# Graph neural network with GINE, multi-head attention and gated recurrent message passing

A Trainium2 kernel in raw Bass, and a series of changes to it. Each change is traced through the code, then its result is given.

Edges are processed in 62 groups of `K = 13` tiles of 128, and in the attention layers `issue` gathers source rows into three `gb` buffers while `chain(g)` and `products(g - 1)` run interleaved as generators, switching at each `yield`. `chain` computes a segmented running maximum and the softmax numerators, passing small results between Vector and Tensor through PSUM banks 6 and 7. `products` multiplies gathered rows by one-hot matrices made on the Scalar engine, writes PSUM banks 0 to 5, and `add` rescales and accumulates them into `acc4` and `accD` on Vector. Every instruction passed to `did` raises its engine's semaphore by one, and the returned token (semaphore, count) is what another engine waits on. The `bank` list keeps, for each PSUM bank, a token recorded once its contents have been read.

## The inputs

The reference program's inputs, by name, type and shape:

~~~text
x: float32 [3125, 64]
src: int32 [103125]
dst: int32 [103125]
edge_attr_16: float32 [103125, 16]
edge_type_16: int32 [103125]
edge_type_4: int32 [103125]
edge_weight1: float32 [103125, 1]
L0_gnn_We: float32 [16, 64]
L0_gnn_be: float32 [64]
L0_gnn_W1: float32 [64, 64]
L0_gnn_b1: float32 [64]
L0_gnn_W2: float32 [64, 64]
L0_gnn_b2: float32 [64]
L1_gnn_We1: float32 [64, 128]
L1_gnn_as_e1: float32 [8, 16]
L1_gnn_ad_e1: float32 [8, 16]
L1_gnn_b_e1: float32 [128]
L1_gnn_bn1_g: float32 [128]
L1_gnn_bn1_b: float32 [128]
L1_gnn_We2: float32 [128, 256]
L1_gnn_as_e2: float32 [8, 32]
L1_gnn_ad_e2: float32 [8, 32]
L1_gnn_b_e2: float32 [32]
L1_gnn_Wd1: float32 [32, 128]
L1_gnn_as_d1: float32 [8, 16]
L1_gnn_ad_d1: float32 [8, 16]
L1_gnn_b_d1: float32 [128]
L1_gnn_bn2_g: float32 [128]
L1_gnn_bn2_b: float32 [128]
L1_gnn_Wd2: float32 [128, 512]
L1_gnn_as_d2: float32 [8, 64]
L1_gnn_ad_d2: float32 [8, 64]
L1_gnn_b_d2: float32 [64]
L2_gnn_W: float32 [4, 64, 64]
L2_gnn_b: float32 [4, 64]
L2_gnn_w_ih: float32 [192, 64]
L2_gnn_w_hh: float32 [192, 64]
L2_gnn_b_ih: float32 [192]
L2_gnn_b_hh: float32 [192]
L3_gnn_weight: float32 [16, 64, 64]
~~~

## The kernel

This version passes the check below. Parts that the changes do not touch are left out, as marked.

~~~python
from contextlib import ExitStack
import concourse.bass as bass
from concourse import mybir
ALU = mybir.AluOpType
ACT = mybir.ActivationFunctionType
AX = mybir.AxisListType.X
F32 = mybir.dt.float32
I32 = mybir.dt.int32
N, E, D = 3125, 103125, 64
NB = 25
NP = NB * 128
ACW = NP + 128
NT = 806
NTP = 812
SP, SL = 116, 896
K = 13
NG = NT // K
BIG = 1.0e30
CH = [(c, min(512, N - c)) for c in range(0, N, 512)]
CHP = [(c, min(512, NP - c)) for c in range(0, NP, 512)]
class Engine:
    def __init__(self, eng, sem):
        self.e, self.sem, self.n, self.seen = eng, sem, 0, {}
    def wait(self, *tokens):
        for t in tokens:
            if t is None:
                continue
            s, v = t
            if self.seen.get(s.name, 0) < v:
                self.seen[s.name] = v
                self.e.wait_ge(s, v)
    def did(self, ins):
        self.n += 1
        ins.then_inc(self.sem, 1)
        return (self.sem, self.n)
    @property
    def last(self):
        return (self.sem, self.n) if self.n else None
def build(nc, I, out):
    with ExitStack() as ctx:
        ctx.enter_context(nc.allow_non_contiguous_dma(reason="bias columns"))
        def sb(name, shape, dt=F32):
            return ctx.enter_context(nc.sbuf_tensor(name, shape, dt))
        def sem(name):
            return ctx.enter_context(nc.semaphore(name))
        V = Engine(nc.vector, sem("s_dve"))
        A = Engine(nc.scalar, sem("s_act"))
        T = Engine(nc.tensor, sem("s_pe"))
        G = Engine(nc.gpsimd, sem("s_pool"))
        S = Engine(nc.sync, sem("s_sync"))
        ps = [ctx.enter_context(nc.psum_tensor(f"ps{i}", [128, 512], F32)) for i in range(8)]
# ... lines 52 to 54 left out
            def __init__(self, name):
                nsem[0] += 1
                self.sem, self.n = sem(f"d_{name}"), 0
            def start(self, q, dst, src, after=()):
                q.wait(*after)
                q.e.dma_start(dst, src).then_inc(self.sem, 16)
                self.n += 16
                return self.all
            @property
            def all(self):
                return (self.sem, self.n)
        def dram(name, shape, dt=F32):
            return nc.dram_tensor(name, shape, dt).ap()
# ... lines 68 to 82 left out
        ACC = sb("ACC", [128, 8 * SL + 8 * NTP])
# ... lines 84 to 91 left out
        R = 8 * K
# ... lines 93 to 124 left out
        for i, (a, b) in enumerate(((0, 403), (403, NT))):
            T.did(nc.tensor.matmul(ps[i][:, 0:b - a], ones[0:1, 0:128], brow[:, a:b], start=True, stop=True))
        V.wait(T.last)
        for i, (a, b) in enumerate(((0, 403), (403, NT))):
# ... lines 129 to 145 left out
        for k in range(2):
            T.did(nc.tensor.transpose(ps[2][0:8, SP * k:SP * (k + 1)], cb[:, 8 * k:8 * k + 8], ident[0:SP, 0:SP]))
        V.wait(T.last)
        V.did(nc.vector.tensor_copy(frow[:, 0:2, :].rearrange("h a p -> h (a p)"), ps[2][0:8, 0:2 * SP]))
        bank[2] = V.last
        def rv(x):
            return x[:, ::-1]
        def scan(dst, src, back, init):
            V.wait(V.last)
            if back:
                V.did(nc.vector.tensor_tensor_scan(out=rv(dst), data0=rv(ne[:, :]), data1=rv(src), initial=init,
                                                   op0=ALU.mult, op1=ALU.add))
            else:
                V.did(nc.vector.tensor_tensor_scan(out=dst, data0=ns[:, :], data1=src, initial=init,
                                                   op0=ALU.mult, op1=ALU.add))
        def carry(ends, back):
# ... lines 162 to 165 left out
            T.wait(V.last, bank[5], bank[6])
            T.did(nc.tensor.transpose(ps[5][0:1, 0:SP], cmp_, ident[0:SP, 0:SP]))
            V.wait(T.last)
            V.did(nc.vector.tensor_copy(er, ps[5][0:1, 0:SP]))
            V.did(nc.vector.memset(cr[:, SP - 1:SP] if back else cr[:, 0:1], 0.0))
            V.wait(V.last)
            if back:
                V.did(nc.vector.tensor_tensor_scan(out=rv(cr[:, 0:SP - 1]), data0=rv(frow[0:1, 1, 1:SP]),
                                                   data1=rv(er[:, 1:SP]), initial=0.0, op0=ALU.mult, op1=ALU.add))
            else:
                V.did(nc.vector.tensor_tensor_scan(out=cr[:, 1:SP], data0=frow[0:1, 0, 0:SP - 1],
                                                   data1=er[:, 0:SP - 1], initial=0.0, op0=ALU.mult, op1=ALU.add))
            T.wait(V.last)
            T.did(nc.tensor.transpose(ps[6][0:SP, 0:1], cr, ident[0:1, 0:1]))
            V.wait(T.last)
            V.did(nc.vector.tensor_copy(res, ps[6][0:SP, 0:1]))
            bank[5] = bank[6] = V.last
            return res
        def reduce_back(src, a, b):
            scan(a, src, False, 0.0)
            scan(a, src, False, carry(a[:, SL - 1:SL], False))
            V.wait(V.last)
            V.did(nc.vector.tensor_tensor(out=b, in0=a, in1=ne[:, :], op=ALU.mult))
            V.wait(V.last)
            V.did(nc.vector.tensor_tensor(out=a, in0=a, in1=b, op=ALU.subtract))
            scan(b, a, True, 0.0)
            scan(b, a, True, carry(b[:, 0:1], True))
        ws = arena[0:SP, 8000:8000 + SL]
        srcS = arena[0:SP, 4000:4000 + SL].bitcast(I32)
# ... lines 195 to 202 left out
        V.wait(V.last)
        V.did(nc.vector.tensor_scalar(sb_, sb_, 1.0, None, ALU.max))
        V.wait(V.last)
        V.did(nc.vector.reciprocal(sb_, sb_))
# ... lines 207 to 209 left out
        V.did(nc.vector.tensor_scalar(ws, ws, 1.0, None, ALU.add))
        wv = wsT[:, :].rearrange("p (q c) -> p c q", c=7)
        for c0, m in ((0, 4), (4, 3)):
            k = c0 // 4
            T.wait(V.last, bank[k])
            for c in range(c0, c0 + m):
                T.did(nc.tensor.transpose(ps[k][:, SP * (c - c0):SP * (c - c0) + SP], ws[:, 128 * c:128 * c + 128],
                                          ident[0:SP, 0:SP]))
            V.wait(T.last)
            V.did(nc.vector.tensor_copy(wv[:, c0:c0 + m, :], ps[k][:, 0:SP * m].rearrange("p (c q) -> p c q", q=SP)))
            bank[k] = V.last
        drow = Dma("trow")
# ... lines 222 to 228 left out
        for o in (cont, whole):
            V.wait(V.last)
            V.did(nc.vector.tensor_scalar(o, o, -1.0, BIG, ALU.add, ALU.mult))
        def to_T(dst):
            for b0 in range(0, NB, 4):
                nb = min(4, NB - b0)
                k = (b0 // 4) % 4
                T.wait(V.last, t_const, bank[k])
                for b in range(b0, b0 + nb):
                    T.did(nc.tensor.transpose(ps[k][0:D, 128 * (b - b0):128 * (b - b0) + 128], xn[:, b, :],
                                              ident[:, :]))
                V.wait(T.last, bank[k])
                V.did(nc.vector.tensor_copy(dst[0:D, 128 * b0:128 * (b0 + nb)], ps[k][0:D, 0:128 * nb]))
                bank[k] = V.last
        def layernorm():
            sq = arena[:, 0:NB * D].rearrange("p (b f) -> p b f", f=D)
            mu, var, rs = small[:, 0:NB], small[:, 32:32 + NB], small[:, 64:64 + NB]
            def br(a):
                return a.unsqueeze(2).to_broadcast([128, NB, D])
            V.wait(V.last)
            V.did(nc.vector.tensor_reduce(out=mu, in_=xn[:, :, :], axis=AX, op=ALU.add))
# ... lines 250 to 265 left out
        def add_transposed(src):
            for b0 in range(0, NB, 8):
                nb = min(8, NB - b0)
                k = (b0 // 8) % 4
                T.wait(V.last, t_const, bank[k])
                for b in range(b0, b0 + nb):
                    T.did(nc.tensor.transpose(ps[k][:, D * (b - b0):D * (b - b0) + D], src[0:D, 128 * b:128 * b + 128],
                                              ident[0:D, 0:D]))
                V.wait(T.last)
                V.did(nc.vector.tensor_tensor(out=xn[:, b0:b0 + nb, :], in0=xn[:, b0:b0 + nb, :],
                                              in1=ps[k][:, 0:D * nb].rearrange("p (b f) -> p b f", f=D), op=ALU.add))
                bank[k] = V.last
        def gather_pass(name, table, idx, F, ready, message=None, FA=64, edge=None, pre=None):
# ... lines 279 to 292 left out
            def adds(parts):
                for t0, m, k, done in parts:
                    V.wait(done)
                    for i in range(m):
                        r = nc.vector.value_load(dstT[0:1, t0 + i:t0 + i + 1], min_val=0, max_val=N)
                        a = acc[0:FA, bass.ds(r, 128)]
                        V.wait(V.last)
                        V.did(nc.vector.tensor_tensor(out=a, in0=a, in1=ps[k][0:FA, 128 * i:128 * i + 128],
                                                      op=ALU.add))
                    bank[k] = V.last
            parts = []
            for g in range(NG):
# ... lines 305 to 313 left out
                t_oh = V.did(nc.vector.tensor_tensor(
                    out=oh[b], in0=iota[:, :].unsqueeze(1).to_broadcast([128, K, 128]),
                    in1=rel[:, g * K:(g + 1) * K].unsqueeze(2).to_broadcast([128, K, 128]), op=ALU.is_equal))
                msg, t_msg = message(g, b, gb[b], arrived, o1)
                T.wait(t_oh, t_msg)
                late, parts = parts, []
                for c, (k0, m) in enumerate(chunks):
                    bk = used[0] % 6
                    used[0] += 1
                    if c == 2:
                        adds(late)
                    T.wait(bank[bk])
                    for i in range(m):
                        T.did(nc.tensor.matmul(ps[bk][0:FA, 128 * i:128 * i + 128],
                                               msg[:, k0 + i, :], oh[b][:, k0 + i, :], start=True, stop=True))
                    parts.append((g * K + k0, m, bk, T.last))
                free_g[b] = free_o[b] = T.last
            adds(parts)
        def plain(g, b, gb, arrived, o1):
            return gb, arrived
# ... lines 334 to 336 left out
        dw.start(S, We[0:16, :], I["L0_gnn_We"][:, :])
        dw.start(S, We[16:17, :], I["L0_gnn_be"].unsqueeze(0))
        dw.start(S, W1, I["L0_gnn_W1"][:, :])
        dw.start(S, W2, I["L0_gnn_W2"][:, :])
        dw.start(S, b1, I["L0_gnn_b1"].unsqueeze(1))
        dw.start(S, b2, I["L0_gnn_b2"].unsqueeze(0))
        V.wait(dl.all)
        V.did(nc.vector.tensor_copy(acc[0:D, 0:NP], xT[0:D, :]))
# ... lines 345 to 355 left out
        def gine(g, b, gb, arrived, o1):
# ... lines 357 to 359 left out
            for k in range(K):
                T.did(nc.tensor.matmul(ps[6 + k // 8][:, 64 * (k % 8):64 * (k % 8) + 64],
                                       ea[b][:, 128 * k:128 * k + 128], We, start=True, stop=True))
            st["ea"][b] = T.last
            V.wait(T.last, arrived, st["m"][b])
# ... lines 365 to 380 left out
        V.wait(V.last)
        V.did(nc.vector.tensor_tensor_scan(out=cum, data0=onz, data1=deg, initial=0.0, op0=ALU.mult, op1=ALU.add))
        V.wait(V.last)
        V.did(nc.vector.tensor_tensor(out=cum, in0=cum, in1=deg, op=ALU.subtract))
        T.wait(V.last, bank[7])
        for b in range(NB):
            T.did(nc.tensor.matmul(ps[7][:, b:b + 1], cum[:, 128 * b:128 * b + 128], onz[:, 0:1],
                                   start=True, stop=True))
        V.wait(T.last)
        V.did(nc.vector.tensor_copy(start[:, :], ps[7][:, 0:NB]))
        bank[7] = V.last
        for i, (c, w) in enumerate(CHP):
            k = i % 2
            T.wait(bank[k], V.last)
            T.did(nc.tensor.matmul(ps[k][0:D, 0:w], W1, acc[0:D, c:c + w], start=True, stop=True))
            A.wait(T.last)
            bank[k] = A.did(nc.scalar.activation(xT[0:D, c:c + w], ps[k][0:D, 0:w], ACT.Gelu, bias=b1))
        for b0 in range(0, NB, 8):
# ... lines 399 to 401 left out
            for b in range(b0, b0 + nb):
                o = ps[k][:, D * (b - b0):D * (b - b0) + D]
                T.did(nc.tensor.matmul(o, xT[0:D, 128 * b:128 * b + 128], W2, start=True, stop=False))
                T.did(nc.tensor.matmul(o, ones[0:1, 0:128], b2, start=False, stop=True))
            V.wait(T.last)
            bank[k] = V.did(nc.vector.tensor_tensor(out=xn[:, b0:b0 + nb, :], in0=xn[:, b0:b0 + nb, :],
# ... lines 408 to 411 left out
        def gat(name, kin, C, W_in, as_in, ad_in, dst):
            HC = 8 * C
            RW = HC + 8
            na = HC // 128
            w = wl[0:kin, 0:HC]
            av, dv = wl[:, 512:512 + HC], wl[:, 1024:1024 + HC]
# ... lines 418 to 430 left out
            for b in range(NB):
                j = b % 4
                T.wait(V.last if b == 0 else None, A.last if b == 0 else None, d.all, bank[j])
                T.did(nc.tensor.matmul(ps[j][:, 0:HC], xT[0:kin, 128 * b:128 * b + 128], w, start=True, stop=True))
                A.wait(T.last, wr[j])
                ta = A.did(nc.scalar.activation(hb[j][:, 8:RW], ps[j][:, 0:HC], ACT.Copy))
                bank[j] = ta
                V.wait(ta, wr[j])
                for k, vec in ((0, av), (1, dv)):
                    V.wait(V.last)
                    V.did(nc.vector.tensor_tensor(out=pr[j], in0=hb[j][:, 8:RW], in1=vec, op=ALU.mult))
                    V.wait(V.last)
                    V.did(nc.vector.tensor_reduce(out=sdn[:, b, :] if k else hb[j][:, 0:8],
                                                  in_=pr[j].rearrange("p (h c) -> p h c", h=8),
                                                  axis=AX, op=ALU.add))
                wr[j] = dt[j].start(S, ht[128 * b:128 * b + 128, :], hb[j], after=(ta, V.last))
            dt[0].start(S, dtb.rearrange("(b p) h -> p b h", p=128), sdn[:, :, :])
            G.wait(*[x.all for x in dt], dz.all, V.last)
# ... lines 449 to 465 left out
            for h in range(8):
                V.did(nc.vector.tensor_tensor_scan(out=ed[:, :, h], data0=ns[:, :], data1=ed[:, :, h],
                                                   initial=ini[:, h:h + 1], op0=ALU.mult, op1=ALU.add))
            UT = ACC[:, 8 * SL:8 * SL + 8 * NTP]
            stv = UT.rearrange("p (q c h) -> p c h q", c=7, h=8)
            sdt_d = dram(name + "_sdt", (128, 8 * NTP))
            n = 0
            for h in range(8):
                for c0, m in ((0, 4), (4, 3)):
                    k = n % 4
                    T.wait(bank[k], V.last)
                    for c in range(c0, c0 + m):
                        T.did(nc.tensor.transpose(ps[k][:, SP * (c - c0):SP * (c - c0) + SP],
                                                  ed[:, 128 * c:128 * c + 128, h], ident[0:SP, 0:SP]))
                    o, i = stv[:, c0:c0 + m, h, :], ps[k][:, 0:SP * m].rearrange("p (c q) -> p c q", q=SP)
                    if n % 2:
                        A.wait(T.last, t_ed.all)
                        bank[k] = A.did(nc.scalar.activation(o, i, ACT.Copy))
                    else:
                        V.wait(T.last)
                        bank[k] = V.did(nc.vector.tensor_copy(o, i))
                    n += 1
            t_sd = Dma(name + "_sdw")
            t_sd.start(S, sdt_d, UT, after=(A.last, V.last))
            V.wait(t_sd.all, T.last)
            V.did(nc.vector.memset(ACC[:, 0:na * ACW], 0.0))
            V.did(nc.vector.memset(accD[:, :], 0.0))
            V.did(nc.vector.memset(cf[:, :, :], -BIG))
            V.did(nc.vector.memset(nsx[:, :, 128:129], 0.0))
            sg = [sem(f"g{j}_{name}") for j in range(3)]
            sl_ = [sem(f"l{j}_{name}") for j in range(2)]
            gb = [pool[:, j * K * RW:(j + 1) * K * RW].rearrange("p (k f) -> p k f", f=RW) for j in range(3)]
            o0 = 3 * K * RW
            oh = pool[:, o0:o0 + K * 128].rearrange("p (k f) -> p k f", f=128)
            t_oh = [None] * K
            free_g = [None] * 3
            free_l = [None, None]
            last_add = [V.last]
            rdy = {}
            S.wait(t_sd.all)
            A.wait(V.last)
            def onehot(g, k, used):
                A.wait(used)
                A.did(nc.scalar.activation(oh[:, k, :], iota[:, :], ACT.Abs, scale=-1.0,
                                           bias=rel[:, g * K + k:g * K + k + 1]))
                A.wait(A.last)
                t_oh[k] = A.did(nc.scalar.activation(oh[:, k, :], oh[:, k, :], ACT.Relu, scale=-1.0,
                                                     bias=onec[:, 0:1]))
            def issue(g):
                b, b3 = g % 2, g % 3
                G.wait(free_g[b3])
                for k in range(K):
                    t = g * K + k
                    nc.gpsimd.indirect_dma_start(
                        out=gb[b3][:, k, :], out_offset=None, in_=ht,
                        in_offset=bass.IndirectOffsetOnAxis(ap=srcT[:, t:t + 1], axis=0)).then_inc(sg[b3], 16)
                S.wait(free_l[b])
                S.e.dma_start(dr[:, b, :], I["dstR"][g, :, :]).then_inc(sl_[b], 16)
                S.e.dma_start(sdl[:, b, :], sdt_d[:, R * g:R * g + R]).then_inc(sl_[b], 16)
            def chain(g):
                b, b3 = g % 2, g % 3
                arrived = (sg[b3], 16 * K * (g // 3 + 1))
                loaded = (sl_[b], 32 * (g // 2 + 1))
                V.wait(loaded)
                V.did(nc.vector.tensor_tensor(out=nsx[:, b, 0:128], in0=dr[:, b, 1:129], in1=dr[:, b, 0:128],
                                              op=ALU.is_equal))
                V.did(nc.vector.tensor_tensor(out=eqf[:, b, :], in0=dr[:, b, 1:129],
                                              in1=dr[:, b, 0:1].to_broadcast([R, 128]), op=ALU.is_equal))
                V.wait(V.last)
                V.did(nc.vector.tensor_scalar(pnx[:, b, :], nsx[:, b, 0:128], -1.0, BIG, ALU.add, ALU.mult))
                V.did(nc.vector.tensor_scalar(eqf[:, b, :], eqf[:, b, :], -1.0, BIG, ALU.add, ALU.mult))
                yield
                sv = gb[b3][:, :, 0:8]
                e2 = et[:, b, :]
                e3 = e2.rearrange("p (k h) -> p k h", h=8)
                V.wait(arrived)
                V.did(nc.vector.tensor_tensor(out=e3, in0=sv, in1=sdl[:, b, :].rearrange("p (k h) -> p k h", h=8),
                                              op=ALU.add))
                free_l[b] = V.last
                V.wait(V.last)
                V.did(nc.vector.scalar_tensor_tensor(out=e2, in0=e2, scalar=0.2, in1=e2, op0=ALU.mult, op1=ALU.max))
                T.wait(V.last, bank[6])
                tk = T.did(nc.tensor.transpose(ps[6][0:R, 0:128], e2, ident[:, :]))
                yield
                fw, t1, ml = fwx[:, 0, :], fwx[:, 1, :], fwx[:, 2, :]
                nef = nsx[:, b, 1:129]
                V.wait(tk)
                tv = V.did(nc.vector.tensor_tensor_scan(out=fw, data0=pnx[:, b, :], data1=ps[6][0:R, 0:128], initial=-BIG,
                                                   op0=ALU.add, op1=ALU.max))
                bank[6] = tv
                yield
                V.wait(tv)
                tv = V.did(nc.vector.tensor_tensor(out=t1, in0=fw, in1=nef, op=ALU.mult))
                V.did(nc.vector.tensor_scalar(lm[:, 0:8], hmask, fw[:, 127:128], None, ALU.mult))
                yield
                V.wait(tv)
                V.did(nc.vector.tensor_tensor(out=t1, in0=fw, in1=t1, op=ALU.subtract))
                V.wait(V.last)
                tv = V.did(nc.vector.tensor_tensor_scan(out=rv(ml), data0=rv(nef), data1=rv(t1), initial=0.0,
                                                   op0=ALU.mult, op1=ALU.add))
                yield
                V.wait(tv)
                V.did(nc.vector.tensor_scalar(lm[:, 8:16], hmask, ml[:, 0:1], None, ALU.mult))
                T.wait(V.last, bank[7])
                for j in range(2):
                    tk = T.did(nc.tensor.matmul(ps[7][0:8, 16 * j:16 * j + K], lm[:, 8 * j:8 * j + 8], kmask,
                                           start=True, stop=True))
                yield
                c0, c1 = cf[:, b, :], cf[:, 1 - b, :]
                r0 = rrow[:, :]
                V.wait(tk)
                V.did(nc.vector.tensor_copy(c0[:, 0:1], c1[:, K:K + 1]))
                V.did(nc.vector.tensor_tensor_scan(out=c0[:, 1:K + 1], data0=whole[:, g * K:g * K + K],
                                                   data1=ps[7][0:8, 0:K], initial=c1[:, K:K + 1],
                                                   op0=ALU.add, op1=ALU.max))
                V.wait(V.last)
                V.did(nc.vector.tensor_tensor(out=r0, in0=c0[:, 0:K], in1=cont[:, g * K:g * K + K], op=ALU.add))
                V.wait(V.last)
                tv = V.did(nc.vector.tensor_tensor(out=r0, in0=r0, in1=ps[7][0:8, 16:16 + K], op=ALU.max))
                T.wait(tv)
                tk = T.did(nc.tensor.matmul(ps[7][0:R, 64:64 + K], hmT, c0[:, 0:K], start=True, stop=True))
                yield
                V.wait(tv)
                V.did(nc.vector.tensor_tensor(out=r0, in0=c0[:, 0:K], in1=r0, op=ALU.subtract))
                V.wait(V.last)
                V.did(nc.vector.tensor_scalar(r0, r0, 0.0, None, ALU.min))
                gxb = gxs[:, b, :]
                A.wait(V.last)
                ta = A.did(nc.scalar.activation(gxb, r0, ACT.Exp))
                yield
                T.wait(ta)
                for i in range(na):
                    tk = T.did(nc.tensor.matmul(ps[7][:, 128 + 16 * i:128 + 16 * i + K], hx[C][:, 128 * i:128 * i + 128],
                                           gxb, start=True, stop=True))
                yield
                V.wait(tk)
                V.did(nc.vector.scalar_tensor_tensor(out=junk[:, :], in0=ps[7][0:R, 64:64 + K], scalar=1.0, in1=kmask,
                                                     op0=ALU.mult, op1=ALU.mult, accum_out=cfc[:, 0:1]))
                V.did(nc.vector.tensor_copy(
                    gex[:, b, 0:na, :],
                    ps[7][:, 128:128 + 16 * na].rearrange("p (i k) -> p i k", k=16)[:, :, 0:K]))
                bank[7] = V.last
                V.wait(V.last)
                V.did(nc.vector.scalar_tensor_tensor(out=ml, in0=eqf[:, b, :], scalar=cfc[:, 0:1], in1=ml,
                                                     op0=ALU.add, op1=ALU.max))
                T.wait(V.last, bank[6])
                tk = T.did(nc.tensor.transpose(ps[6][:, 0:R], ml, ident[0:R, 0:R]))
                yield
                V.wait(tk)
                V.did(nc.vector.tensor_tensor(out=e2, in0=e2, in1=ps[6][:, 0:R], op=ALU.subtract))
                bank[6] = V.last
                A.wait(V.last)
                ta = A.did(nc.scalar.activation(e2, e2, ACT.Exp))
                yield
                V.wait(ta)
                tv = V.did(nc.vector.tensor_tensor(out=sv, in0=e3, in1=wsT[:, g * K:g * K + K].unsqueeze(2)
                                              .to_broadcast([128, K, 8]), op=ALU.mult))
                yield
                V.wait(tv)
                gv = gb[b3][:, :, 8:RW].rearrange("p k (h c) -> p k h c", h=8)
                V.did(nc.vector.tensor_tensor(out=gv, in0=gv, in1=sv.unsqueeze(3).to_broadcast([128, K, 8, C]),
                                              op=ALU.mult))
                rdy[g] = V.last
                yield
            def add(t, b, k, fb, db, do, done):
                r = nc.vector.value_load(dstT[0:1, t:t + 1], min_val=0, max_val=N)
                a1 = acc4[:, 0:na, bass.ds(r, 1)]
                d1 = accD[:, bass.ds(r, 1)]
                V.wait(last_add[0])
                V.did(nc.vector.tensor_tensor(out=a1, in0=a1, in1=gex[:, b, 0:na, k:k + 1], op=ALU.mult))
                V.did(nc.vector.tensor_tensor(out=d1, in0=d1, in1=gxs[:, b, k:k + 1], op=ALU.mult))
                V.wait(V.last, done)
                aw = acc4[:, 0:na, bass.ds(r, 128)]
                dw_ = accD[:, bass.ds(r, 128)]
                V.did(nc.vector.tensor_tensor(out=aw, in0=aw, in1=ps[fb][:, 0:128 * na].rearrange(
                    "p (i c) -> p i c", i=na), op=ALU.add))
                V.did(nc.vector.tensor_tensor(out=dw_, in0=dw_, in1=ps[db][0:8, do:do + 128], op=ALU.add))
                bank[fb] = bank[db] = last_add[0] = V.last
            def products(g):
                b, b3 = g % 2, g % 3
                T.wait(rdy[g])
                late = []
                for k in range(K):
                    t = g * K + k
                    if na < 4:
                        fb = db = t % 6
                        do = 128 * na
                    else:
                        fb, db, do = t % 4, 4 + t % 2, 0
                    T.wait(bank[fb], bank[db], t_oh[k])
                    for i in range(na):
                        T.did(nc.tensor.matmul(ps[fb][:, 128 * i:128 * i + 128],
                                               gb[b3][:, k, 8 + 128 * i:136 + 128 * i], oh[:, k, :],
                                               start=True, stop=True))
                    T.did(nc.tensor.matmul(ps[db][0:8, do:do + 128], gb[b3][:, k, 0:8], oh[:, k, :],
                                           start=True, stop=True))
                    late.append((t, b, k, fb, db, do, T.last))
                    if g + 1 < NG:
                        onehot(g + 1, k, T.last)
                    if k == K - 1:
                        free_g[b3] = T.last
                    if len(late) > (1 if na == 4 else 2):
                        add(*late.pop(0))
                    yield
                while late:
                    add(*late.pop(0))
                    yield
            for k in range(K):
                onehot(0, k, None)
            issue(0)
            for g in range(NG + 1):
                if g + 1 < NG:
                    issue(g + 1)
                live = ([products(g - 1)] if g else []) + ([chain(g)] if g < NG else [])
                while live:
                    for x in list(live):
                        if next(x, 0) == 0:
                            live.remove(x)
            V.wait(V.last)
            V.did(nc.vector.tensor_scalar(accD[:, 0:NP], accD[:, 0:NP], 1e-16, None, ALU.add))
            V.wait(V.last)
            V.did(nc.vector.reciprocal(accD[:, 0:NP], accD[:, 0:NP]))
            T.wait(V.last)
            n = 0
            for c, w_ in CHP:
                for i in range(na):
                    k = n % 4
                    n += 1
                    T.wait(bank[k])
                    T.did(nc.tensor.matmul(ps[k][:, 0:w_], hx[C][:, 128 * i:128 * i + 128], accD[:, c:c + w_],
                                           start=True, stop=True))
                    V.wait(T.last)
                    a = acc4[:, i, c:c + w_]
                    bank[k] = V.did(nc.vector.tensor_tensor(out=a, in0=a, in1=ps[k][:, 0:w_], op=ALU.mult))
            if dst is None:
                return
            d = Dma(name + "_b")
            S.wait(V.last)
            d.start(S, small[0:C, 0:1], dst[1].unsqueeze(1))
            T.wait(V.last)
            V.wait(d.all)
            for j, (c, w_) in enumerate(CHP):
                k = 4 + j % 2
                T.wait(bank[k])
                for i in range(na):
                    T.did(nc.tensor.matmul(ps[k][0:C, 0:w_], sel[C], acc4[:, i, c:c + w_], start=(i == 0),
                                           stop=(i == na - 1)))
                V.wait(T.last)
                bank[k] = V.did(nc.vector.tensor_scalar(dst[0][0:C, c:c + w_], ps[k][0:C, 0:w_], 0.125,
                                                        small[0:C, 0:1], ALU.mult, ALU.add))
        nsx = sb("nsx", [R, 2, 129])
        pnx = sb("pnx", [R, 2, 128])
        eqf = sb("eqf", [R, 2, 128])
        dr = sb("dr", [R, 2, 130], I32)
        sdl = sb("sdl", [128, 2, R])
        et = sb("et", [128, 2, R])
        fwx = sb("fwx", [R, 3, 128])
        lm = sb("lm", [R, 16])
        cf = sb("cf", [8, 2, K + 1])
        rrow = sb("rrow", [8, K])
# ... lines 726 to 731 left out
        def batchnorm(b_in, g_in, bb_in, name):
# ... lines 733 to 736 left out
            for j, x in enumerate((b_in, g_in, bb_in)):
                d.start(S, p[:, j:j + 1], x.unsqueeze(1))
            V.wait(d.all, V.last)
            v = acc[:, 0:N]
# ... lines 741 to 769 left out
        L = "L1_gnn_"
# ... lines 771 to 797 left out
        dg.start(S, bhh, I["L2_bhh"][:, :])
        dg.start(S, bt, I["L2_gnn_b"].rearrange("t e -> (t e)").unsqueeze(0))
        V.wait(dg.all)
        V.did(nc.vector.tensor_tensor(out=brz, in0=bih[:, 0:2], in1=bhh[:, 0:2], op=ALU.add))
        def table(name, wts, width, bias):
# ... lines 803 to 809 left out
            for b in range(NB):
                j = b % 4
                for i, c in enumerate(range(0, width, 512)):
# ... lines 813 to 815 left out
                    T.did(nc.tensor.matmul(ps[k][:, 0:w], xT[0:D, 128 * b:128 * b + 128], wts[:, c:c + w],
                                           start=True, stop=bias is None))
                    if bias is not None:
                        T.did(nc.tensor.matmul(ps[k][:, 0:w], ones[0:1, 0:128], bias[:, c:c + w],
                                               start=False, stop=True))
                    if i:
                        V.wait(T.last, wr[j])
                        bank[k] = V.did(nc.vector.tensor_copy(hb[j][:, c:c + w], ps[k][:, 0:w]))
                    else:
                        A.wait(T.last, wr[j])
                        bank[k] = A.did(nc.scalar.activation(hb[j][:, c:c + w], ps[k][:, 0:w], ACT.Copy))
# ... lines 827 to 830 left out
        for stp in range(5):
# ... lines 832 to 835 left out
            for i, (c, w) in enumerate(CHP):
# ... lines 837 to 839 left out
                pr, pz, pi, ph = (ps[4 * j + q][0:D, 0:w] for q in range(4))
                T.wait(V.last if i == 0 else None, A.last if i == 0 else None, *[bank[4 * j + q] for q in range(4)])
                for q, o in ((0, pr), (1, pz)):
                    T.did(nc.tensor.matmul(o, wih[:, 64 * q:64 * q + 64], a, start=True, stop=False))
                    T.did(nc.tensor.matmul(o, whh[:, 64 * q:64 * q + 64], h, start=False, stop=True))
                T.did(nc.tensor.matmul(pi, wih[:, 128:192], a, start=True, stop=True))
                T.did(nc.tensor.matmul(ph, whh[:, 128:192], h, start=True, stop=True))
                r, z, n = r_[:, j, 0:w], z_[:, j, 0:w], n_[:, j, 0:w]
                A.wait(T.last, V.last)
# ... lines 849 to 876 left out
        def normed(g, b, gb, arrived, o1):
            V.wait(arrived)
            V.did(nc.vector.tensor_tensor(out=gb, in0=gb, in1=ew[:, g * K:(g + 1) * K].unsqueeze(2)
                                          .to_broadcast([128, K, D]), op=ALU.mult))
            return gb, V.last
        gather_pass("l3", tb.rearrange("n (t e) -> (n t) e", e=D), idx16, D, (*rd, V.last, T.last), normed)
        V.wait(V.last)
        V.did(nc.vector.tensor_scalar(acc[0:D, 0:NP], acc[0:D, 0:NP], 0.0, None, ALU.max))
        add_transposed(acc)
        layernorm()
# ... lines 887 to 891 left out
def kernel(**inputs):
# ... lines 893 to 898 left out
    def pad(v, n, fill=0):
        return np.concatenate([v, np.full((n - v.shape[0],) + v.shape[1:], fill, v.dtype)])
    def lay_t(v, fill=0):
        return pad(v, NT * 128, fill).reshape(NT, 128).T
# ... lines 903 to 940 left out
    aps = {k[2:]: nc.dram_tensor(k, v.shape, mybir.dt.from_np(v.dtype), kind="ExternalInput").ap()
           for k, v in arr.items()}
    out = nc.dram_tensor("o", (N, D), F32, kind="ExternalOutput").ap()
# ... lines 944 to 947 left out
~~~

## The check

Each version is built for the chip and then run in the instruction-level simulator with its race detector on. The run must end, and the outputs must be finite and agree with the reference within bounds. A version can fail by a data race (a PSUM bank conflict among them), a semaphore race, a deadlock, NaN or inf, wrong values, a read of memory that it has not written, or a refusal by the build. The simulator fills memory that was never written with NaN and refuses most reads of bytes that still belong to an earlier tile.

## Change 1, to the kernel above

~~~diff
--- before.py
+++ after.py
@@ -591,14 +591,15 @@
                 V.did(nc.vector.tensor_scalar(r0, r0, 0.0, None, ALU.min))
                 gxb = gxs[:, b, :]
                 A.wait(V.last)
-                ta = A.did(nc.scalar.activation(gxb, r0, ACT.Exp))
-                yield
-                T.wait(ta)
+                A.did(nc.scalar.activation(gxb, r0, ACT.Exp))
+                T.wait(V.last)
+                T.did(nc.tensor.matmul(ps[7][0:R, 64:64 + K], hmT, c0[:, 0:K], start=True, stop=True))
+                T.wait(A.last)
                 for i in range(na):
-                    tk = T.did(nc.tensor.matmul(ps[7][:, 128 + 16 * i:128 + 16 * i + K], hx[C][:, 128 * i:128 * i + 128],
+                    T.did(nc.tensor.matmul(ps[7][:, 128 + 16 * i:128 + 16 * i + K], hx[C][:, 128 * i:128 * i + 128],
                                            gxb, start=True, stop=True))
                 yield
-                V.wait(tk)
+                V.wait(T.last)
                 V.did(nc.vector.scalar_tensor_tensor(out=junk[:, :], in0=ps[7][0:R, 64:64 + K], scalar=1.0, in1=kmask,
                                                      op0=ALU.mult, op1=ALU.mult, accum_out=cfc[:, 0:1]))
                 V.did(nc.vector.tensor_copy(
@@ -609,9 +610,9 @@
                 V.did(nc.vector.scalar_tensor_tensor(out=ml, in0=eqf[:, b, :], scalar=cfc[:, 0:1], in1=ml,
                                                      op0=ALU.add, op1=ALU.max))
                 T.wait(V.last, bank[6])
-                tk = T.did(nc.tensor.transpose(ps[6][:, 0:R], ml, ident[0:R, 0:R]))
-                yield
-                V.wait(tk)
+                T.did(nc.tensor.transpose(ps[6][:, 0:R], ml, ident[0:R, 0:R]))
+                yield
+                V.wait(T.last)
                 V.did(nc.vector.tensor_tensor(out=e2, in0=e2, in1=ps[6][:, 0:R], op=ALU.subtract))
                 bank[6] = V.last
                 A.wait(V.last)
~~~

In chain, a matmul of `hmT` with `c0` is issued after the Exp, the yield between Exp and the `hx[C]` matmuls goes, and two Vector waits name `T.last` instead of `tk`. Two things are to be checked: whether `ps[7][0:R, 64:64 + K]` holds the finished product of the current `c0` when `cfc` is computed, and whether `T.last`, read after a yield, covers the matmuls or transpose being consumed.

`c0` is filled by the `tensor_copy` and the scan, and the matmul of `hmT` after `T.wait(tv)` is still there. The added matmul has the same operands and `start=True`, so it writes the same product again. Its `T.wait(V.last)` names the `ALU.min` instruction, since no yield stands between, and that follows both Vector reads of bank 7, the scan and the `ALU.max`. `cf[:, b, :]` is next written in `chain(g + 2)`. `T.wait(A.last)` names the Exp for the same reason, so the `hx[C]` matmuls read a finished `gxb`.

After a yield, `products` may have issued more matmuls, so `T.last` is a count at or above that of the last `hx[C]` matmul or of the transpose. The Trainium skill's TensorE page states that matmuls complete in program order, and a transpose is a matmul, so that count covers both. The later matmuls wait only on tokens of instructions already issued, so no circle forms. They write banks 0 to 5 and leave `ps[6]` and `ps[7]` alone.

Verdict: it passes the check.

Result: the version passed the check.

## Change 2, to the kernel above

~~~diff
--- before.py
+++ after.py
@@ -573,7 +573,7 @@
                 yield
                 c0, c1 = cf[:, b, :], cf[:, 1 - b, :]
                 r0 = rrow[:, :]
-                V.wait(tk)
+                V.wait(T.last, V.last)
                 V.did(nc.vector.tensor_copy(c0[:, 0:1], c1[:, K:K + 1]))
                 V.did(nc.vector.tensor_tensor_scan(out=c0[:, 1:K + 1], data0=whole[:, g * K:g * K + K],
                                                    data1=ps[7][0:8, 0:K], initial=c1[:, K:K + 1],
@@ -581,11 +581,9 @@
                 V.wait(V.last)
                 V.did(nc.vector.tensor_tensor(out=r0, in0=c0[:, 0:K], in1=cont[:, g * K:g * K + K], op=ALU.add))
                 V.wait(V.last)
-                tv = V.did(nc.vector.tensor_tensor(out=r0, in0=r0, in1=ps[7][0:8, 16:16 + K], op=ALU.max))
-                T.wait(tv)
-                tk = T.did(nc.tensor.matmul(ps[7][0:R, 64:64 + K], hmT, c0[:, 0:K], start=True, stop=True))
-                yield
-                V.wait(tv)
+                V.did(nc.vector.tensor_tensor(out=r0, in0=r0, in1=ps[7][0:8, 16:16 + K], op=ALU.max))
+                yield
+                V.wait(V.last)
                 V.did(nc.vector.tensor_tensor(out=r0, in0=c0[:, 0:K], in1=r0, op=ALU.subtract))
                 V.wait(V.last)
                 V.did(nc.vector.tensor_scalar(r0, r0, 0.0, None, ALU.min))
~~~

In chain, the `hmT` matmul and its `tk` are removed, and waits on `tk` and `tv` become waits on `T.last` and `V.last`. Two things are to be checked: whether `V.wait(T.last, V.last)` covers the `lm` matmuls and the earlier writes of `cf`, and whether `ps[7][0:R, 64:64 + K]` holds this group's `c0` product when the `junk` instruction reads it.

After the yield that follows the two `lm` matmuls, `T.last` is a count at or above the second one, so the scan reads a finished `ps[7][0:8, 0:K]` and the `ALU.max` instruction a finished `ps[7][0:8, 16:16 + K]`. `V.last` is at or above every Vector instruction issued so far, among them the previous group's scan into `cf[:, 1 - b, :]`. Both waits hold.

The `junk` instruction reads `ps[7][0:R, 64:64 + K]`, columns 64 to 76. In `chain`, the remaining writes to `ps[7]` are the `lm` matmuls, at columns 0 to 12 and 16 to 28, and the `hx[C]` matmuls, from column 128 up. `products` writes banks 0 to 5. During all 62 groups nothing fills columns 64 to 76, and `V.wait(tk)` there waits for the last `hx[C]` matmul, not for a write of those columns.

`cfc` is thus the same leftover in every group instead of this group's `c0`; `gine` wrote those columns at `k = 9`, so it is not NaN. It enters `ml` through a maximum where `eqf` is 0, and `ml` is subtracted from `e2` before Exp. `gxs` still rescales the accumulated sums by the real `c0` and `r0`. The two parts of one target's softmax no longer share a maximum, so the outputs are wrong.

Verdict: it gives wrong values.

Result: the version gave wrong values.

~~~text
output 0 (3125, 64): relative error 8.150e-02 (under 2e-2 is asked for); farthest at (642, 55): -0.6241795420646667 for 0.08261772245168686
~~~

## Change 3, on top of change 1

~~~diff
--- before.py
+++ after.py
@@ -500,7 +500,6 @@
             t_oh = [None] * K
             free_g = [None] * 3
             free_l = [None, None]
-            last_add = [V.last]
             rdy = {}
             S.wait(t_sd.all)
             A.wait(V.last)
@@ -545,35 +544,35 @@
                 V.wait(V.last)
                 V.did(nc.vector.scalar_tensor_tensor(out=e2, in0=e2, scalar=0.2, in1=e2, op0=ALU.mult, op1=ALU.max))
                 T.wait(V.last, bank[6])
-                tk = T.did(nc.tensor.transpose(ps[6][0:R, 0:128], e2, ident[:, :]))
+                T.did(nc.tensor.transpose(ps[6][0:R, 0:128], e2, ident[:, :]))
                 yield
                 fw, t1, ml = fwx[:, 0, :], fwx[:, 1, :], fwx[:, 2, :]
                 nef = nsx[:, b, 1:129]
-                V.wait(tk)
-                tv = V.did(nc.vector.tensor_tensor_scan(out=fw, data0=pnx[:, b, :], data1=ps[6][0:R, 0:128], initial=-BIG,
+                V.wait(T.last, V.last)
+                V.did(nc.vector.tensor_tensor_scan(out=fw, data0=pnx[:, b, :], data1=ps[6][0:R, 0:128], initial=-BIG,
                                                    op0=ALU.add, op1=ALU.max))
-                bank[6] = tv
-                yield
-                V.wait(tv)
-                tv = V.did(nc.vector.tensor_tensor(out=t1, in0=fw, in1=nef, op=ALU.mult))
+                bank[6] = V.last
+                yield
+                V.wait(V.last)
+                V.did(nc.vector.tensor_tensor(out=t1, in0=fw, in1=nef, op=ALU.mult))
                 V.did(nc.vector.tensor_scalar(lm[:, 0:8], hmask, fw[:, 127:128], None, ALU.mult))
                 yield
-                V.wait(tv)
+                V.wait(V.last)
                 V.did(nc.vector.tensor_tensor(out=t1, in0=fw, in1=t1, op=ALU.subtract))
                 V.wait(V.last)
-                tv = V.did(nc.vector.tensor_tensor_scan(out=rv(ml), data0=rv(nef), data1=rv(t1), initial=0.0,
+                V.did(nc.vector.tensor_tensor_scan(out=rv(ml), data0=rv(nef), data1=rv(t1), initial=0.0,
                                                    op0=ALU.mult, op1=ALU.add))
                 yield
-                V.wait(tv)
+                V.wait(V.last)
                 V.did(nc.vector.tensor_scalar(lm[:, 8:16], hmask, ml[:, 0:1], None, ALU.mult))
                 T.wait(V.last, bank[7])
                 for j in range(2):
-                    tk = T.did(nc.tensor.matmul(ps[7][0:8, 16 * j:16 * j + K], lm[:, 8 * j:8 * j + 8], kmask,
+                    T.did(nc.tensor.matmul(ps[7][0:8, 16 * j:16 * j + K], lm[:, 8 * j:8 * j + 8], kmask,
                                            start=True, stop=True))
                 yield
                 c0, c1 = cf[:, b, :], cf[:, 1 - b, :]
                 r0 = rrow[:, :]
-                V.wait(tk)
+                V.wait(T.last, V.last)
                 V.did(nc.vector.tensor_copy(c0[:, 0:1], c1[:, K:K + 1]))
                 V.did(nc.vector.tensor_tensor_scan(out=c0[:, 1:K + 1], data0=whole[:, g * K:g * K + K],
                                                    data1=ps[7][0:8, 0:K], initial=c1[:, K:K + 1],
@@ -581,11 +580,9 @@
                 V.wait(V.last)
                 V.did(nc.vector.tensor_tensor(out=r0, in0=c0[:, 0:K], in1=cont[:, g * K:g * K + K], op=ALU.add))
                 V.wait(V.last)
-                tv = V.did(nc.vector.tensor_tensor(out=r0, in0=r0, in1=ps[7][0:8, 16:16 + K], op=ALU.max))
-                T.wait(tv)
-                tk = T.did(nc.tensor.matmul(ps[7][0:R, 64:64 + K], hmT, c0[:, 0:K], start=True, stop=True))
-                yield
-                V.wait(tv)
+                V.did(nc.vector.tensor_tensor(out=r0, in0=r0, in1=ps[7][0:8, 16:16 + K], op=ALU.max))
+                yield
+                V.wait(V.last)
                 V.did(nc.vector.tensor_tensor(out=r0, in0=c0[:, 0:K], in1=r0, op=ALU.subtract))
                 V.wait(V.last)
                 V.did(nc.vector.tensor_scalar(r0, r0, 0.0, None, ALU.min))
@@ -616,13 +613,13 @@
                 V.did(nc.vector.tensor_tensor(out=e2, in0=e2, in1=ps[6][:, 0:R], op=ALU.subtract))
                 bank[6] = V.last
                 A.wait(V.last)
-                ta = A.did(nc.scalar.activation(e2, e2, ACT.Exp))
-                yield
-                V.wait(ta)
-                tv = V.did(nc.vector.tensor_tensor(out=sv, in0=e3, in1=wsT[:, g * K:g * K + K].unsqueeze(2)
+                A.did(nc.scalar.activation(e2, e2, ACT.Exp))
+                yield
+                V.wait(A.last)
+                V.did(nc.vector.tensor_tensor(out=sv, in0=e3, in1=wsT[:, g * K:g * K + K].unsqueeze(2)
                                               .to_broadcast([128, K, 8]), op=ALU.mult))
                 yield
-                V.wait(tv)
+                V.wait(V.last)
                 gv = gb[b3][:, :, 8:RW].rearrange("p k (h c) -> p k h c", h=8)
                 V.did(nc.vector.tensor_tensor(out=gv, in0=gv, in1=sv.unsqueeze(3).to_broadcast([128, K, 8, C]),
                                               op=ALU.mult))
@@ -632,7 +629,7 @@
                 r = nc.vector.value_load(dstT[0:1, t:t + 1], min_val=0, max_val=N)
                 a1 = acc4[:, 0:na, bass.ds(r, 1)]
                 d1 = accD[:, bass.ds(r, 1)]
-                V.wait(last_add[0])
+                V.wait(V.last)
                 V.did(nc.vector.tensor_tensor(out=a1, in0=a1, in1=gex[:, b, 0:na, k:k + 1], op=ALU.mult))
                 V.did(nc.vector.tensor_tensor(out=d1, in0=d1, in1=gxs[:, b, k:k + 1], op=ALU.mult))
                 V.wait(V.last, done)
@@ -641,7 +638,7 @@
                 V.did(nc.vector.tensor_tensor(out=aw, in0=aw, in1=ps[fb][:, 0:128 * na].rearrange(
                     "p (i c) -> p i c", i=na), op=ALU.add))
                 V.did(nc.vector.tensor_tensor(out=dw_, in0=dw_, in1=ps[db][0:8, do:do + 128], op=ALU.add))
-                bank[fb] = bank[db] = last_add[0] = V.last
+                bank[fb] = bank[db] = V.last
             def products(g):
                 b, b3 = g % 2, g % 3
                 T.wait(rdy[g])
@@ -665,12 +662,10 @@
                         onehot(g + 1, k, T.last)
                     if k == K - 1:
                         free_g[b3] = T.last
-                    if len(late) > (1 if na == 4 else 2):
+                    if len(late) > 1:
                         add(*late.pop(0))
                     yield
-                while late:
-                    add(*late.pop(0))
-                    yield
+                add(*late.pop(0))
             for k in range(K):
                 onehot(0, k, None)
             issue(0)
~~~

Saved tokens in chain and `last_add` give way to each engine's `last`, the earlier `hmT` matmul goes, and products keeps one pending add, issued once after its loop. Two things are to be checked: whether every entry of `late` is added before its `ps[fb]` and `ps[db]` are rewritten, and whether the remaining `hmT` matmul fills `ps[7][0:R, 64:64 + K]` from a finished `c0` before `cfc` needs it.

Each trip of `products` appends one entry and pops one once `late` holds two, so 12 adds fall in trips 1 to 12 and the call after the loop issues the thirteenth. When the matmuls of tile t are issued, the adds through t-2 have been. For `na == 4`, `db` was last read by the add of t-2 and `fb` by that of t-4; otherwise `t % 6` gives t-6. Their tokens are in `bank`, and the generator ends before `products(g + 1)` starts. In `add`, `V.wait(V.last)` names a count at or above the previous add, so overlapping windows stay ordered.

The `hmT` matmul stands after `T.wait(V.last)`, which names the `ALU.min` instruction. The `c0` scan and the `ALU.max` come before that with waits between, so `c0` is finished and Vector's reads of bank 7 are over. `V.wait(T.last)` after the `hx[C]` matmuls covers it, being issued earlier on Tensor, before `junk` reads it. The other replaced tokens become the same or larger counts on the same semaphore, all of instructions already issued.

Verdict: it passes the check.

Result: the version passed the check.
